# A change to a kernel

A Trainium2 kernel in raw Bass. Each change is traced through the code before it is run; then its result is given, and at the end why.

## The inputs

From the reference program:

~~~python
kernel_name = 'mk_flamingo_gated_d1_seqx_r8_8b3bd0'
~~~

The reference program's inputs, by name, type and shape:

~~~text
x: float32 [2, 256, 256]
ctx_512: float32 [2, 512, 64]
g_xattn: float32 [1]
g_ffn: float32 [1]
L0_xattn_Wq: float32 [256, 256]
L0_xattn_Wkv_expand: float32 [512, 64]
L0_xattn_Wout: float32 [256, 256]
L0_ffn_router_weight: float32 [64, 256]
L0_ffn_gate_up_proj: float32 [64, 256, 192]
L0_ffn_down_proj: float32 [64, 96, 256]
~~~

## The kernel

This version passes the check below. Parts that the changes do not touch are left out, as marked.

~~~python
from contextlib import ExitStack
import concourse.bass as bass
from concourse import mybir
ALU = mybir.AluOpType
ACT = mybir.ActivationFunctionType
AX = mybir.AxisListType
F32 = mybir.dt.float32
BF16 = mybir.dt.bfloat16
F32R = mybir.dt.float32r
U32 = mybir.dt.uint32
P = 128
B, S, H = 2, 256, 256
NH, HD, L = 16, 16, 64
E, I, TOPK, CAP = 64, 96, 8, 128
TILES = B * S // P
QT = S // P
KC = H // P
VW = HD + 1
HP = 32
HEADS = B * NH
EPS = 1e-5
BIG = 1e30
WORK = 4352
FAR = 16384
NO_TOKEN = 1024
IDS = 5
XE_RING = Y_RING = 4
UNROLL = 4
LOOKAHEAD = 8
EARLY = 40
CHUNK = 4
SCORES = 4
ROWS = TILES * TOPK
ADDS_FROM = EARLY + 4
TWO_ADDS_FROM = 56
# ... lines 36 to 39 left out
        self.static = isinstance(self.i, int)
    def plus(self, d):
        return Expert(self.i, self.slot + d)
    def from_(self, first):
        return not self.static or self.e >= first
    def exists(self):
        return not self.static or 0 <= self.e < E
def pipeline(eng, step):
    for s in range(-LOOKAHEAD, UNROLL):
        step(Expert(0, s), False)
    with eng.Fori(1, EARLY // UNROLL) as i:
        for u in range(UNROLL):
            step(Expert(i, u), False)
    for s in range(EARLY, EARLY + 2 * UNROLL):
        step(Expert(0, s), True)
    with eng.Fori(EARLY // UNROLL + 2, (E - LOOKAHEAD) // UNROLL) as i:
        for u in range(UNROLL):
            step(Expert(i, u), True)
    for s in range(E - LOOKAHEAD, E + 3):
        step(Expert(0, s), True)
def flamingo_moe(nc, x, ctx_kv, g_xattn, g_ffn, wq, wkv, wout, router, gate_up, down, out):
    with ExitStack() as stack:
        def sb(name, shape, dt=F32):
            return stack.enter_context(nc.sbuf_tensor(name, shape, dt))
        def sem(name):
            return stack.enter_context(nc.semaphore(name))
        bank = [stack.enter_context(nc.psum_tensor(f"bank{i}", [P, 512], F32)) for i in range(8)]
        xn2_dram = nc.dram_tensor("xn2_dram", (TILES * P, H), F32, kind="Internal").ap()
        ye_dram = nc.dram_tensor("ye_dram", (EARLY * CAP, H), F32, kind="Internal").ap()
        gate_w = sb("gate_w", [P, E, KC * 2 * I])
        down_w = sb("down_w", [I, E, H])
        x_sb = sb("x_sb", [P, TILES, H])
        xn = sb("xn", [P, TILES, H])
        ident = sb("ident", [P, P])
# ... lines 74 to 76 left out
        ones = sb("ones", [P, P], BF16)
        tokens = sb("tokens", [P, TILES * P])
        ids = sb("ids", [P, TILES, E, IDS], BF16)
        gates = sb("gates", [P, 2])
        tgates = sb("tgates", [P, 2])
        eps = sb("eps", [P, 1])
        stats = sb("stats", [P, TILES, 6])
        mv = sb("mv", [P, TILES, 2])
# ... lines 85 to 93 left out
        router_sb = sb("router_sb", [E, H])
        rT = sb("rT", [P, KC, E])
        expert_far = sb("expert_far", [P, EARLY])
        xe = sb("xe", [P, XE_RING, H])
# ... lines 98 to 100 left out
        work = sb("work", [P, WORK])
        def carver(tensor, words):
            used = [0]
            def take(n, dt=F32, parts=P):
                a = tensor[0:parts, used[0]:used[0] + n]
                used[0] += n
                assert used[0] <= words
                return a if dt == F32 else a.bitcast(dt)
            return take
        late = gate_w[:, EARLY:E, :].rearrange("p e n -> p (e n)")
        LATE = (E - EARLY) * KC * 2 * I
        take = carver(late, LATE)
        qT = take(4 * B * S).rearrange("p (g t) -> p g t", g=4)
        kT = take(4 * B * S).rearrange("p (g t) -> p g t", g=4)
        v_sb = take(TILES * NH * HP).rearrange("p (t h w) -> p t h w", t=TILES, w=HP)
        after_qkv = late[:, 4 * B * S * 2 + TILES * NH * HP:LATE]
        take = carver(after_qkv, 3072)
        xnT = take(KC * B * S).rearrange("p (k t) -> p k t", k=KC)
        wqT = take(KC * NH * HP).rearrange("p (k h d) -> p k h d", k=KC, d=HP)
        wkT = take(NH * HP, parts=L).rearrange("p (h d) -> p h d", d=HP)
        ctxT = take(B * S, parts=L)
        take = carver(after_qkv, 3072)
        score = [take(3 * P) for _ in range(SCORES)]
        probT = [take(3 * P) for _ in range(2)]
        take = carver(work, WORK)
        wq_sb = take(KC * H).rearrange("p (o i) -> p o i", o=KC)
        wkv_sb = take(4 * L).rearrange("p (r l) -> p r l", r=4)
        ctx_sb = take(TILES * L).rearrange("p (t l) -> p t l", t=TILES)
        wvT = take(H, parts=L)
        wout_sb = take(KC * H).rearrange("p (o i) -> p o i", o=KC)
        wout_pad = take(KC * NH * HP).rearrange("p (o h d) -> p o h d", o=KC, d=HP)
        woT = take(4 * H).rearrange("p (g n) -> p g n", g=4)
        take = carver(work, WORK)
        attT = take(4 * S).rearrange("p (g t) -> p g t", g=4)
        xn2T = [take(KC * P).rearrange("p (k t) -> p k t", k=KC) for _ in range(2)]
        take = carver(work, WORK)
# ... lines 137 to 152 left out
        C_EXPERTS = -(-ROWS * H // (KC * 2 * I))
        c_sb = gate_w[:, 0:C_EXPERTS, :].rearrange("p e n -> p (e n)")[:, 0:ROWS * H].rearrange(
            "p (r n) -> p r n", r=ROWS)
        x_in, wq_in, ctx_in, wkv_in, wout_in, router_in, gates_in = (
            sem(n) for n in ("x_in", "wq_in", "ctx_in", "wkv_in", "wout_in", "router_in", "gates_in"))
        gate_w_in, gate_w_late_in, down_w_in = sem("gate_w_in"), sem("gate_w_late_in"), sem("down_w_in")
        consts = sem("consts")
        turned = sem("turned")
        wqT_done, wkvT_done, ctxT_done, woT_done, rT_done = (
            sem(n) for n in ("wqT_done", "wkvT_done", "ctxT_done", "woT_done", "rT_done"))
        wout_padded = sem("wout_padded")
        xn_done, xnT_done = sem("xn_done"), sem("xnT_done")
        std_done, var_done = sem("std_done"), sem("var_done")
        k_mm, k_done, v_mm, v_done, q_mm, q_done = (
            sem(n) for n in ("k_mm", "k_done", "v_mm", "v_done", "q_mm", "q_done"))
        scored, masked, exped, probs_turned = (sem(n) for n in ("scored", "masked", "exped", "probs_turned"))
        inverted, scaled = sem("inverted"), sem("scaled")
        probT_act, probT_dve, pv_done = (sem(n) for n in ("probT_act", "probT_dve", "pv_done"))
# ... lines 171 to 184 left out
        c_cleared = sem("c_cleared")
        c_in = [sem(f"c_in{i}") for i in range(TILES)]
        added, out_done, stored = sem("added"), sem("out_done"), sem("stored")
        dve_step, act_step = sem("dve_step"), sem("act_step")
        n_consts = [0]
        x_tiles = x.rearrange("b (t p) h -> p (b t) h", p=P)
        out_tiles = out.rearrange("b (t p) h -> p (b t) h", p=P)
        block = stack.enter_context(nc.Block())
        @block.sync
        def _(sp):
            sp.dma_start(x_sb[:], x_tiles).then_inc(x_in, 16)
            sp.dma_start(wkv_sb, wkv.rearrange("(r p) l -> p r l", p=P)).then_inc(wkv_in, 16)
            for b in range(B):
                sp.dma_start(ctx_sb[:, QT * b:QT * b + QT, :],
                             ctx_kv[b, 0:S, :].rearrange("(t p) l -> p t l", p=P)).then_inc(ctx_in, 16)
            sp.dma_start(wq_sb, wq.rearrange("(o p) i -> p o i", p=P)).then_inc(wq_in, 16)
            sp.dma_start(gates[:, 0:1], g_xattn.partition_broadcast(P)).then_inc(gates_in, 16)
            sp.dma_start(gates[:, 1:2], g_ffn.partition_broadcast(P)).then_inc(gates_in, 16)
            sp.dma_start(wout_sb[:], wout.rearrange("(o p) i -> p o i", p=P)).then_inc(wout_in, 16)
            sp.dma_start(router_sb[:], router).then_inc(router_in, 16)
            def load_gate(e, signal):
                sp.dma_start(gate_w[:, e:e + CHUNK, :],
                             gate_up[e:e + CHUNK].rearrange("e (p c) f -> p e (c f)", c=KC)).then_inc(signal, 16)
            for e in range(0, E, CHUNK):
                if e < EARLY:
                    load_gate(e, gate_w_in)
                sp.dma_start(down_w[:, e:e + CHUNK, :],
                             down[e:e + CHUNK].rearrange("e i h -> i e h")).then_inc(down_w_in, 16)
            sp.wait_ge(pv_done, HEADS)
            for t in range(TILES):
                sp.wait_ge(xn2_done, t + 1)
                sp.dma_start(xn2_dram[t * P:t * P + P, :], xn[:, t, :]).then_inc(xn2_stored, 16)
            for e in range(EARLY, E, CHUNK):
                load_gate(e, gate_w_late_in)
            with sp.Fori(0, EARLY // UNROLL) as i:
                for u in range(UNROLL):
                    e = Expert(i, u)
                    sp.wait_ge(y_done, e.e + 1)
                    sp.dma_start(ye_dram.rearrange("(e s) h -> s e h", s=CAP)[:, bass.ds(e.e, 1), :]
                                 .rearrange("s a h -> s (a h)"), y_sb[u]).then_inc(y_out[u], 16)
            for t in range(TILES):
                sp.wait_ge(out_done, t + 1)
                sp.dma_start(out_tiles[:, t, :], xn[:, t, :]).then_inc(stored, 16)
            sp.wait_ge(stored, 16 * TILES)
        @block.gpsimd
        def _(pool):
            def const(ins):
                n_consts[0] += 1
                ins.then_inc(consts, 1)
            const(pool.memset(ident[:], 0.0))
            pool.wait_ge(consts, 1)
            const(pool.affine_select(out=ident[:], in_=ident[:], compare_op=ALU.not_equal, fill=1.0, base=0,
                                     pattern=[[-1, P]], channel_multiplier=1))
            const(pool.memset(wqT[:, :, :, HD:HP], 0.0))
            const(pool.memset(wkT[:, :, HD:HP], 0.0))
            const(pool.memset(v_sb[:, :, :, HD:HP], 0.0))
            const(pool.memset(wout_pad[:, :, :, HD:HP], 0.0))
            const(pool.memset(eps[:], EPS))
            const(pool.memset(mask[:], 0.0))
            pool.wait_ge(consts, n_consts[0])
            for c in (0, 2):
                const(pool.affine_select(out=mask[:, c * P:c * P + P], in_=mask[:, c * P:c * P + P],
                                         compare_op=ALU.is_ge, fill=BIG, base=0, pattern=[[-1, P]],
                                         channel_multiplier=1))
            pool.wait_ge(wout_in, 16)
            for o in range(KC):
                pool.tensor_copy(wout_pad[:, o, :, 0:HD],
                                 wout_sb[:, o, :].rearrange("p (h d) -> p h d", d=HD)).then_inc(wout_padded, 1)
            const(pool.memset(ones[:], 1.0))
            pool.wait_ge(consts, n_consts[0])
            const(pool.affine_select(out=earlier[:], in_=ones[:], compare_op=ALU.is_gt, fill=0.0, base=0,
                                     pattern=[[1, P]], channel_multiplier=-1))
            def count_up(out, pattern, base, per_partition):
                const(pool.iota(out, pattern=pattern, base=base, channel_multiplier=per_partition,
                                allow_small_or_imprecise_dtypes=True))
            count_up(slot1[:], [[1, P]], 1, 0)
            count_up(ids[:, :, :, 0], [[0, TILES], [0, E]], 0, 1)
            count_up(ids[:, :, :, 1], [[P, TILES], [0, E]], -NO_TOKEN, 0)
            count_up(tokens[:], [[1, TILES * P]], 0, 0)
            count_up(expert_far[:], [[-CAP, EARLY]], FAR, 0)
            const(pool.memset(xe[:], 0.0))
            pool.wait_ge(consts, n_consts[0])
            for n in range(HEADS):
                pool.wait_ge(inverted, n + 1)
                for qt, cols in enumerate((slice(0, P), slice(P, 3 * P))):
                    part = score[n % SCORES][:, cols]
                    pool.tensor_scalar(part, part, rrec[:, n, qt:qt + 1], 1.0, ALU.mult, ALU.mult).then_inc(scaled, 1)
            pool.wait_ge(xn2_stored, 16 * TILES)
            last_token, last_row = pool.to_reg(TILES * P - 1), pool.to_reg(EARLY * CAP - 1)
            def gather_tokens(e):
                pool.wait_ge(slots_done, e + 1)
                if e >= XE_RING:
                    pool.wait_ge(xe_turned, e - XE_RING + 1)
                pool.indirect_dma_start(
                    out=xe[:, e % XE_RING, :], out_offset=None, in_=xn2_dram,
                    in_offset=bass.IndirectOffsetOnAxis(ap=slot_token[:, e:e + 1], axis=0),
                    bounds_check=last_token, oob_is_err=False).then_inc(xe_in[e % XE_RING], 16)
            def gather_rows(c):
                if c == 0:
# ... lines 284 to 310 left out
        def _(pe):
            def turn_blocks(pairs, signal):
                for src, d in pairs:
                    k, m = src.shape
                    last = nc.tensor.transpose(d, src, ident[0:k, 0:k])
                last.then_inc(signal, 1)
            pe.wait_ge(consts, 2)
            pe.wait_ge(wkv_in, 16)
            turn_blocks([(wkv_sb[:, r, :], bank[1][0:L, r * P:r * P + P]) for r in range(4)], turned)
            pe.wait_ge(ctx_in, 32)
            turn_blocks([(ctx_sb[:, t, :], bank[2][0:L, t * P:t * P + P]) for t in range(TILES)], turned)
            pe.wait_ge(wq_in, 16)
            turn_blocks([(wq_sb[:, o, k * P:k * P + P], bank[0][:, (k * KC + o) * P:(k * KC + o + 1) * P])
                               for k in range(KC) for o in range(KC)], turned)
            pe.wait_ge(wkvT_done, 2)
            pe.wait_ge(ctxT_done, 1)
            pe.wait_ge(consts, n_consts[0])
            for g in range(4):
                nc.tensor.matmul(bank[4 + g][:], wkT[:, 4 * g:4 * g + 4, :].rearrange("p h d -> p (h d)"), ctxT,
                                 start=True, stop=True).then_inc(k_mm, 1)
            pe.wait_ge(xn_done, TILES)
            for k in range(KC):
                if k == 0:
                    pe.wait_ge(ctxT_done, 1)
                turn_blocks([(xn[:, t, k * P:k * P + P], bank[2 + k][:, t * P:t * P + P])
                                   for t in range(TILES)], turned)
            pe.wait_ge(wqT_done, 1)
            for t in range(TILES):
                last = nc.tensor.matmul(bank[t // 2][:, (t % 2) * H:(t % 2) * H + H], ctxT[:, t * P:t * P + P], wvT,
                                        start=True, stop=True)
                if t % 2:
                    last.then_inc(v_mm, 1)
            pe.wait_ge(xnT_done, KC)
            for g in range(4):
                pe.wait_ge(k_done, g + 1)
                for k in range(KC):
                    last = nc.tensor.matmul(bank[4 + g][:],
                                            wqT[:, k, 4 * g:4 * g + 4, :].rearrange("p h d -> p (h d)"),
                                            xnT[:, k, :], start=(k == 0), stop=(k == KC - 1))
                last.then_inc(q_mm, 1)
            pe.wait_ge(wout_padded, KC)
            pe.wait_ge(v_done, 2)
            for o in range(KC):
                turn_blocks([(wout_pad[:, o, 4 * g:4 * g + 4, :].rearrange("p h d -> p (h d)"),
                              bank[o][:, g * P:g * P + P]) for g in range(4)], turned)
            pe.wait_ge(router_in, 16)
            turn_blocks([(router_sb[:, k * P:k * P + P], bank[2][:, k * E:k * E + E]) for k in range(KC)], turned)
            pe.wait_ge(woT_done, KC)
            pe.wait_ge(rT_done, 1)
            pe.wait_ge(q_done, 4)
            def scores(n):
                b, h = n // NH, n % NH
                g, j = h // 4, h % 4
                rows = slice(HP * j, HP * j + HD)
                if n >= 4:
                    pe.wait_ge(masked, 2 * (n - 3))
                nc.tensor.matmul(bank[j][:, 0:P], qT[rows, g, b * S:b * S + P], kT[rows, g, b * S:b * S + P],
                                 start=True, stop=True)
                nc.tensor.matmul(bank[j][:, P:3 * P], qT[rows, g, b * S + P:b * S + S], kT[rows, g, b * S:b * S + S],
                                 start=True, stop=True).then_inc(scored, 1)
            def turn_probs(n):
                pe.wait_ge(scaled, 2 * n + 2)
                if n >= 2:
                    pe.wait_ge(probT_act if n % 2 == 0 else probT_dve, (n - 2) // 2 + 1)
                for c in range(3):
                    last = nc.tensor.transpose(bank[4 + n % 2][:, c * P:c * P + P],
                                               score[n % SCORES][:, c * P:c * P + P], ident[:])
                last.then_inc(probs_turned, 1)
            def turn_of(group):
                return group + (group > QT * 2)
# ... lines 381 to 397 left out
            def project(b):
                pe.wait_ge(attT_done, 4 * (b + 1))
                for qt in range(QT):
                    for g in range(4):
                        last = nc.tensor.matmul(bank[7][:, qt * H:qt * H + H], attT[:, g, qt * P:qt * P + P],
                                                woT[:, g, :], start=(g == 0), stop=(g == 3))
                last.then_inc(projected, 1)
# ... lines 405 to 411 left out
                if i - 4 == NH + 1:
                    project(0)
            project(1)
            pe.wait_ge(masked, 2 * HEADS)
            for t in range(TILES):
                pe.wait_ge(xn2_done, t + 1)
                turn_blocks([(xn[:, t, k * P:k * P + P], bank[t][:, k * P:k * P + P]) for k in range(KC)],
# ... lines 419 to 428 left out
                    last = nc.tensor.matmul(bank[7][:, t * E:t * E + E], earlier[:] if q == t else ones[:],
                                            rselb[:, q, :], start=(q == 0), stop=(q == t))
            last.then_inc(counted, 1)
            pe.wait_ge(gate_w_in, 16 * (EARLY // CHUNK))
            pe.wait_ge(down_w_in, 16 * (E // CHUNK))
            def step(s, late_part):
                if s.static and s.e == EARLY:
                    pe.wait_ge(gate_w_late_in, 16 * ((E - EARLY) // CHUNK))
                a = s.plus(LOOKAHEAD - 1)
                if a.exists():
                    pe.wait_ge(onehot_done, a.e + 1)
# ... lines 440 to 480 left out
                if a.exists():
# ... lines 482 to 486 left out
                    w = down_w[:, bass.ds(a.e, 1), :].rearrange("p a n -> p (a n)")
                    nc.tensor.matmul(bank[2][:, 0:H], hT[a.slot % 2], w, start=True, stop=True).then_inc(y_mm, 1)
                a = s.plus(-1)
                if a.exists():
                    pe.wait_ge(hid_done, a.e + 1)
                    if a.from_(1):
                        pe.wait_ge(hT_done, a.e)
                    nc.tensor.transpose(bank[5][0:I, 0:P], hid[a.slot % 2], ident[:]).then_inc(hid_turned, 1)
            pipeline(pe, step)
        @block.scalar
        def _(act):
            copy = nc.scalar.copy
            act.wait_ge(turned, 2)
            copy(ctxT, bank[2][0:L, :]).then_inc(ctxT_done, 1)
            act.wait_ge(consts, n_consts[0])
            act.wait_ge(var_done, 1)
            nc.scalar.activation(std[:], mv[:, :, 1], ACT.Sqrt, bias=eps[:]).then_inc(std_done, 1)
            for g in range(4):
                if g % 2:
                    act.wait_ge(k_mm, g + 1)
                    copy(kT[:, g, :], bank[4 + g][:]).then_inc(act_step, 1)
                    act.wait_ge(act_step, g // 2 + 1)
                    act.wait_ge(k_done, g)
                    nc.scalar.sem_inc(k_done, 1)
            act.wait_ge(turned, 5)
            copy(xnT[:, 1, :], bank[3][:]).then_inc(xnT_done, 1)
            act.wait_ge(v_mm, 2)
            for t in (2, 3):
                last = copy(v_sb[:, t, :, 0:HD], bank[1][:, (t % 2) * H:(t % 2) * H + H]
                            .rearrange("p (h d) -> p h d", d=HD))
            last.then_inc(v_done, 1)
            for g in (1, 3):
                act.wait_ge(q_mm, g + 1)
                copy(qT[:, g, :], bank[4 + g][:]).then_inc(q_done, 1)
            for o in range(KC):
                act.wait_ge(turned, 6 + o)
                copy(woT[:, :, o * P:o * P + P], bank[o][:].rearrange("p (g n) -> p g n", g=4)).then_inc(woT_done, 1)
            act.wait_ge(turned, 6 + KC)
            copy(rT[:].rearrange("p k n -> p (k n)"), bank[2][:, 0:KC * E]).then_inc(rT_done, 1)
            act.wait_ge(gates_in, 32)
            nc.scalar.activation(tgates[:], gates[:], ACT.Tanh).then_inc(tanh_done, 1)
            for i in range(HEADS + 5):
                if i < HEADS:
                    for qt in range(QT):
                        act.wait_ge(masked, 2 * i + qt + 1)
                        part = score[i % SCORES][:, 0:P] if qt == 0 else score[i % SCORES][:, P:3 * P]
                        nc.scalar.activation(part, part, ACT.Exp, bias=rmin[:, i, qt:qt + 1], scale=-1.0,
# ... lines 534 to 556 left out
            def step(s, late_part):
                a = s
                if a.exists():
                    act.wait_ge(gu_mm, a.e + 1)
                    if a.from_(2):
                        act.wait_ge(hid_done, a.e - 1)
                    nc.scalar.activation(sil[a.slot % 2], bank[3 + a.slot % 2][:, 0:I], ACT.Silu).then_inc(silu_done, 1)
                a = s.plus(-2)
                if a.exists():
                    act.wait_ge(y_mm, a.e + 1)
                    w = slot_weight[:, bass.ds(a.e, 1)]
                    if late_part and a.from_(EARLY):
                        if a.from_(EARLY + 1):
                            act.wait_ge(scattered, a.e - EARLY)
                        nc.scalar.activation(y_high[:], bank[2][:, 0:H], ACT.Copy, scale=w).then_inc(y_high_done, 1)
                    else:
                        if a.from_(Y_RING):
                            act.wait_ge(y_out[a.slot], a.i * 16)
                        nc.scalar.activation(y_sb[a.slot], bank[2][:, 0:H], ACT.Copy, scale=w).then_inc(y_done, 1)
                a = s.plus(-1)
                if a.exists():
                    act.wait_ge(hid_turned, a.e + 1)
                    if a.from_(2):
                        act.wait_ge(y_mm, a.e - 1)
                    copy(hT[a.slot % 2], bank[5][0:I, 0:P]).then_inc(hT_done, 1)
            pipeline(act, step)
        @block.vector
        def _(dve):
            v = nc.vector
            steps = [0]
            def then(ins):
                steps[0] += 1
                ins.then_inc(dve_step, 1)
                dve.wait_ge(dve_step, steps[0])
            dve.wait_ge(consts, n_consts[0])
            dve.wait_ge(x_in, 16)
            for t in range(TILES):
                then(v.bn_stats(stats[:, t, :], x_sb[:, t, :]))
            for t in range(TILES):
                last = v.bn_aggr(mv[:, t, :], stats[:, t, :])
            last.then_inc(var_done, 1)
            dve.wait_ge(turned, 1)
            v.tensor_copy(wkT[:, :, 0:HD], bank[1][0:L, 0:H].rearrange("p (h d) -> p h d", d=HD)).then_inc(wkvT_done, 1)
            v.tensor_copy(wvT, bank[1][0:L, H:2 * H]).then_inc(wkvT_done, 1)
            dve.wait_ge(std_done, 1)
            then(v.reciprocal(rstd[:], std[:]))
            for t in range(TILES):
                v.tensor_scalar(xn[:, t, :], x_sb[:, t, :], mv[:, t, 0:1], rstd[:, t:t + 1],
                                ALU.subtract, ALU.mult).then_inc(xn_done, 1)
            dve.wait_ge(turned, 3)
            for k in range(KC):
                last = v.tensor_scalar(wqT[:, k, :, 0:HD],
                                       bank[0][:, k * H:k * H + H].rearrange("p (h d) -> p h d", d=HD),
                                       -float(HD) ** -0.5, None, ALU.mult)
                if k == 0:
                    then(last)
            last.then_inc(wqT_done, 1)
            for g in range(4):
                if g % 2 == 0:
                    dve.wait_ge(k_mm, g + 1)
                    if g:
                        dve.wait_ge(k_done, g)
                    v.tensor_copy(kT[:, g, :], bank[4 + g][:]).then_inc(k_done, 1)
            dve.wait_ge(turned, 4)
            v.tensor_copy(xnT[:, 0, :], bank[2][:]).then_inc(xnT_done, 1)
            dve.wait_ge(v_mm, 1)
            for t in (0, 1):
                last = v.tensor_copy(v_sb[:, t, :, 0:HD], bank[0][:, (t % 2) * H:(t % 2) * H + H]
                                     .rearrange("p (h d) -> p h d", d=HD))
                if t == 0:
                    then(last)
            last.then_inc(v_done, 1)
            for g in (0, 2):
                dve.wait_ge(q_mm, g + 1)
                v.tensor_copy(qT[:, g, :], bank[4 + g][:]).then_inc(q_done, 1)
            def mask_scores(n):
                dve.wait_ge(scored, n + 1)
                if n >= SCORES:
                    dve.wait_ge(probs_turned, n - SCORES + 1)
                for qt, cols in enumerate((slice(0, P), slice(P, 3 * P))):
                    v.tensor_tensor_reduce(score[n % SCORES][:, cols], bank[n % 4][:, cols], mask[:, cols], 1.0, BIG,
                                           ALU.add, ALU.min, rmin[:, n, qt:qt + 1]).then_inc(masked, 1)
# ... lines 639 to 653 left out
                if b == B - 1:
                    last.then_inc(var_done, 1)
            dve.wait_ge(tanh_done, 1)
            for i in range(HEADS + 3):
                if i < HEADS:
                    mask_scores(i)
                n = i - 1
# ... lines 661 to 664 left out
                if 0 <= n < HEADS and n % 2 == 1:
                    dve.wait_ge(probs_turned, n + 1)
                    if n >= 2:
                        dve.wait_ge(pv_done, n - 1)
                    v.tensor_copy(probT[1], bank[5][:, 0:3 * P]).then_inc(probT_dve, 1)
                if i == NH + 6:
# ... lines 671 to 677 left out
            def over_experts(a):
                return a.unsqueeze(2).broadcast_to([P, TILES, E])
# ... lines 680 to 724 left out
            def step(s, late_part):
                a = s.plus(LOOKAHEAD)
                if a.exists():
                    if a.from_(2):
                        dve.wait_ge(slots_mm, a.e - 1)
                    for t in range(TILES):
                        last = v.tensor_scalar(onehot[a.slot % 2][:, t, :], slot1[:],
                                               place1[:].rearrange("p t e -> p (t e)")[:, bass.ds(a.e + t * E, 1)],
                                               None, ALU.is_equal)
                    last.then_inc(onehot_done, 1)
                a = s.plus(LOOKAHEAD - 1)
                if a.exists():
                    dve.wait_ge(slots_mm, a.e + 1)
                    v.tensor_scalar(slot_token[:, bass.ds(a.e, 1)], bank[0][:, 0:1], float(NO_TOKEN),
                                    bank[0][:, 1:2], ALU.add, ALU.add)
                    v.tensor_reduce(slot_weight[:, bass.ds(a.e, 1)], bank[0][:, 2:IDS], AX.X,
                                    ALU.add).then_inc(slots_done, 1)
                if s.static and s.e == -2:
                    find_rows()
                a = s.plus(1)
                if a.exists():
                    dve.wait_ge(xe_turned, a.e + 1)
                    if a.from_(2):
                        dve.wait_ge(gu_mm, a.e - 1)
                    v.tensor_copy(xeT[a.slot % 2].rearrange("p k t -> p (k t)"),
                                  bank[1][:, 0:KC * P]).then_inc(xeT_done, 1)
                a = s
                if a.exists():
                    dve.wait_ge(silu_done, a.e + 1)
                    if a.from_(2):
                        dve.wait_ge(hid_turned, a.e - 1)
                    v.tensor_tensor(hid[a.slot % 2], sil[a.slot % 2], bank[3 + a.slot % 2][:, I:2 * I],
                                    ALU.mult).then_inc(hid_done, 1)
                a = s.plus(-2)
                if late_part and a.exists() and a.from_(EARLY):
                    if a.from_(EARLY + 1):
                        dve.wait_ge(scattered, a.e - EARLY)
                    v.tensor_scalar(scatter[:], tokens[:], slot_token[:, bass.ds(a.e, 1)], None,
                                    ALU.is_equal).then_inc(scatter_done, 1)
                    dve.wait_ge(y_high_done, a.e - (EARLY - 1))
                    v.scalar_tensor_tensor(out=y_low[:], in0=bank[2][:, 0:H], scalar=slot_weight[:, bass.ds(a.e, 1)],
                                           in1=y_high[:].bitcast(F32), op0=ALU.mult,
                                           op1=ALU.subtract).then_inc(y_low_done, 1)
                if s.static and s.e < ADDS_FROM:
                    return
                if late_part:
                    if s.static and s.e >= TWO_ADDS_FROM:
                        c = TWO_ADDS_FROM - ADDS_FROM + 2 * (s.e - TWO_ADDS_FROM)
                        for n in (c, c + 1):
                            if n < ROWS:
                                add_rows(Expert(0, n))
                    else:
                        add_rows(s.plus(-ADDS_FROM))
# ... lines 778 to 783 left out
_INS = ['x', 'ctx_512', 'g_xattn', 'g_ffn', 'L0_xattn_Wq', 'L0_xattn_Wkv_expand', 'L0_xattn_Wout',
        'L0_ffn_router_weight', 'L0_ffn_gate_up_proj', 'L0_ffn_down_proj']
_OUTS = [((B, S, H), 'float32')]
def kernel(**inputs):
# ... lines 788 to 793 left out
    for name in _INS:
        a = _np.ascontiguousarray(inputs[name])
        arrays[f"in_{name}_dram"] = a
        args.append(nc.dram_tensor(f"in_{name}_dram", a.shape, _mybir.dt.from_np(a.dtype), kind="ExternalInput").ap())
    for i, (shape, dtype) in enumerate(_OUTS):
        dt = _mybir.dt.from_np(_np.dtype(dtype))
        args.append(nc.dram_tensor(f"out_{i}_dram", shape, dt, kind="ExternalOutput").ap())
# ... lines 801 to 805 left out
~~~

## The check

Each version is built for the chip and then run in the instruction-level simulator with its race detector on. The run must end, and the outputs must be finite and agree with the reference within bounds. A version can fail by a data race, a semaphore race, a deadlock, NaN or inf, wrong values, a read of memory that it has not written, or a refusal by the build. The simulator fills memory that was never written with NaN and refuses most reads of bytes that still belong to an earlier tile. The race detector takes semaphore waits and drains, with what follows from them, as order. Queue order serves between TensorE's matmuls and transposes, except in the row-tile case below; on another engine it does not order a compute instruction's write after an earlier compute instruction's read, whatever the distance. It also counts as data races, when nothing orders them, two engines on one PSUM bank and 32-partition quadrant, reads included; two matmuls from different row tiles of one tiling mode into one bank and quadrant; and two Pool instructions in which different Q7 cores both read or both write the same 16 partitions, the cores being counted from each operand's start partition. A wait on an engine's compute instruction covers its earlier compute instructions. Most reads of SBUF or PSUM bytes last written under another tensor's name are refused, padding included.

## Change 1, to the kernel above

~~~diff
--- before.py
+++ after.py
@@ -15,8 +15,9 @@
 TILES = B * S // P
 QT = S // P
 KC = H // P
-VW = HD + 1
 HP = 32
+GROUPS = NH * HD // P
+RESERVED = 32
 HEADS = B * NH
 EPS = 1e-5
 BIG = 1e30
@@ -44,10 +45,14 @@
         return not self.static or self.e >= first
     def exists(self):
         return not self.static or 0 <= self.e < E
-def pipeline(eng, step):
+def pipeline(eng, step, before_reserved=lambda: None):
     for s in range(-LOOKAHEAD, UNROLL):
         step(Expert(0, s), False)
-    with eng.Fori(1, EARLY // UNROLL) as i:
+    with eng.Fori(1, RESERVED // UNROLL) as i:
+        for u in range(UNROLL):
+            step(Expert(i, u), False)
+    before_reserved()
+    with eng.Fori(RESERVED // UNROLL, EARLY // UNROLL) as i:
         for u in range(UNROLL):
             step(Expert(i, u), False)
     for s in range(EARLY, EARLY + 2 * UNROLL):
@@ -78,6 +83,7 @@
         tokens = sb("tokens", [P, TILES * P])
         ids = sb("ids", [P, TILES, E, IDS], BF16)
         gates = sb("gates", [P, 2])
+        head_rows = sb("head_rows", [P, P // HD])
         tgates = sb("tgates", [P, 2])
         eps = sb("eps", [P, 1])
         stats = sb("stats", [P, TILES, 6])
@@ -107,29 +113,36 @@
                 assert used[0] <= words
                 return a if dt == F32 else a.bitcast(dt)
             return take
-        late = gate_w[:, EARLY:E, :].rearrange("p e n -> p (e n)")
-        LATE = (E - EARLY) * KC * 2 * I
-        take = carver(late, LATE)
-        qT = take(4 * B * S).rearrange("p (g t) -> p g t", g=4)
-        kT = take(4 * B * S).rearrange("p (g t) -> p g t", g=4)
+        def carver(tensor, words):
+            used = [0]
+            def take(n, dt=F32, parts=P):
+                a = tensor[0:parts, used[0]:used[0] + n]
+                used[0] += n
+                assert used[0] <= words
+                return a if dt == F32 else a.bitcast(dt)
+            return take
+        take = carver(gate_w[:, RESERVED:E, :].rearrange("p e n -> p (e n)"), (E - RESERVED) * KC * 2 * I)
+        qT = take(GROUPS * B * S).rearrange("p (g t) -> p g t", g=GROUPS)
+        kT = take(NH * B * S).rearrange("p (h t) -> p h t", h=NH)
         v_sb = take(TILES * NH * HP).rearrange("p (t h w) -> p t h w", t=TILES, w=HP)
-        after_qkv = late[:, 4 * B * S * 2 + TILES * NH * HP:LATE]
-        take = carver(after_qkv, 3072)
         xnT = take(KC * B * S).rearrange("p (k t) -> p k t", k=KC)
-        wqT = take(KC * NH * HP).rearrange("p (k h d) -> p k h d", k=KC, d=HP)
-        wkT = take(NH * HP, parts=L).rearrange("p (h d) -> p h d", d=HP)
+        take = carver(xe[:].rearrange("p r n -> p (r n)"), XE_RING * H)
+        wqT = take(KC * H).rearrange("p (k n) -> p k n", k=KC)
         ctxT = take(B * S, parts=L)
-        take = carver(after_qkv, 3072)
-        score = [take(3 * P) for _ in range(SCORES)]
-        probT = [take(3 * P) for _ in range(2)]
         take = carver(work, WORK)
         wq_sb = take(KC * H).rearrange("p (o i) -> p o i", o=KC)
         wkv_sb = take(4 * L).rearrange("p (r l) -> p r l", r=4)
         ctx_sb = take(TILES * L).rearrange("p (t l) -> p t l", t=TILES)
-        wvT = take(H, parts=L)
         wout_sb = take(KC * H).rearrange("p (o i) -> p o i", o=KC)
         wout_pad = take(KC * NH * HP).rearrange("p (o h d) -> p o h d", o=KC, d=HP)
+        wkT = take(H, parts=L)
+        wvT = take(H, parts=L)
+        take(H)
         woT = take(4 * H).rearrange("p (g n) -> p g n", g=4)
+        take = carver(work, WORK)
+        take(4 * S)
+        score = [take(3 * P) for _ in range(SCORES)]
+        probT = [take(3 * P) for _ in range(2)]
         take = carver(work, WORK)
         attT = take(4 * S).rearrange("p (g t) -> p g t", g=4)
         xn2T = [take(KC * P).rearrange("p (k t) -> p k t", k=KC) for _ in range(2)]
@@ -156,15 +169,15 @@
         x_in, wq_in, ctx_in, wkv_in, wout_in, router_in, gates_in = (
             sem(n) for n in ("x_in", "wq_in", "ctx_in", "wkv_in", "wout_in", "router_in", "gates_in"))
         gate_w_in, gate_w_late_in, down_w_in = sem("gate_w_in"), sem("gate_w_late_in"), sem("down_w_in")
-        consts = sem("consts")
+        ident_built, eps_built, v_padded, consts = sem("ident_built"), sem("eps_built"), sem("v_padded"), sem("consts")
+        heads_built, k_act, k_dve = sem("heads_built"), sem("k_act"), sem("k_dve")
         turned = sem("turned")
         wqT_done, wkvT_done, ctxT_done, woT_done, rT_done = (
             sem(n) for n in ("wqT_done", "wkvT_done", "ctxT_done", "woT_done", "rT_done"))
         wout_padded = sem("wout_padded")
         xn_done, xnT_done = sem("xn_done"), sem("xnT_done")
         std_done, var_done = sem("std_done"), sem("var_done")
-        k_mm, k_done, v_mm, v_done, q_mm, q_done = (
-            sem(n) for n in ("k_mm", "k_done", "v_mm", "v_done", "q_mm", "q_done"))
+        k_mm, v_mm, v_done, q_mm, q_done = sem("k_mm"), sem("v_mm"), sem("v_done"), sem("q_mm"), sem("q_done")
         scored, masked, exped, probs_turned = (sem(n) for n in ("scored", "masked", "exped", "probs_turned"))
         inverted, scaled = sem("inverted"), sem("scaled")
         probT_act, probT_dve, pv_done = (sem(n) for n in ("probT_act", "probT_dve", "pv_done"))
@@ -185,7 +198,7 @@
         c_cleared = sem("c_cleared")
         c_in = [sem(f"c_in{i}") for i in range(TILES)]
         added, out_done, stored = sem("added"), sem("out_done"), sem("stored")
-        dve_step, act_step = sem("dve_step"), sem("act_step")
+        dve_step = sem("dve_step")
         n_consts = [0]
         x_tiles = x.rearrange("b (t p) h -> p (b t) h", p=P)
         out_tiles = out.rearrange("b (t p) h -> p (b t) h", p=P)
@@ -206,7 +219,7 @@
                 sp.dma_start(gate_w[:, e:e + CHUNK, :],
                              gate_up[e:e + CHUNK].rearrange("e (p c) f -> p e (c f)", c=KC)).then_inc(signal, 16)
             for e in range(0, E, CHUNK):
-                if e < EARLY:
+                if e < RESERVED:
                     load_gate(e, gate_w_in)
                 sp.dma_start(down_w[:, e:e + CHUNK, :],
                              down[e:e + CHUNK].rearrange("e i h -> i e h")).then_inc(down_w_in, 16)
@@ -214,7 +227,7 @@
             for t in range(TILES):
                 sp.wait_ge(xn2_done, t + 1)
                 sp.dma_start(xn2_dram[t * P:t * P + P, :], xn[:, t, :]).then_inc(xn2_stored, 16)
-            for e in range(EARLY, E, CHUNK):
+            for e in range(RESERVED, E, CHUNK):
                 load_gate(e, gate_w_late_in)
             with sp.Fori(0, EARLY // UNROLL) as i:
                 for u in range(UNROLL):
@@ -231,27 +244,31 @@
             def const(ins):
                 n_consts[0] += 1
                 ins.then_inc(consts, 1)
-            const(pool.memset(ident[:], 0.0))
-            pool.wait_ge(consts, 1)
-            const(pool.affine_select(out=ident[:], in_=ident[:], compare_op=ALU.not_equal, fill=1.0, base=0,
-                                     pattern=[[-1, P]], channel_multiplier=1))
-            const(pool.memset(wqT[:, :, :, HD:HP], 0.0))
-            const(pool.memset(wkT[:, :, HD:HP], 0.0))
-            const(pool.memset(v_sb[:, :, :, HD:HP], 0.0))
+            pool.memset(ident[:], 0.0).then_inc(ident_built, 1)
+            pool.wait_ge(ident_built, 1)
+            pool.affine_select(out=ident[:], in_=ident[:], compare_op=ALU.not_equal, fill=1.0, base=0,
+                               pattern=[[-1, P]], channel_multiplier=1).then_inc(ident_built, 1)
+            pool.memset(head_rows[:], 1.0).then_inc(heads_built, 1)
+            pool.wait_ge(heads_built, 1)
+            pool.affine_select(out=head_rows[:], in_=head_rows[:], compare_op=ALU.is_ge, fill=0.0, base=0,
+                               pattern=[[-HD, P // HD]], channel_multiplier=1).then_inc(heads_built, 1)
+            pool.wait_ge(heads_built, 2)
+            pool.affine_select(out=head_rows[:], in_=head_rows[:], compare_op=ALU.is_ge, fill=0.0, base=HD - 1,
+                               pattern=[[HD, P // HD]], channel_multiplier=-1).then_inc(heads_built, 1)
+            pool.memset(eps[:], EPS).then_inc(eps_built, 1)
+            pool.memset(v_sb[:, :, :, HD:HP], 0.0).then_inc(v_padded, 1)
             const(pool.memset(wout_pad[:, :, :, HD:HP], 0.0))
-            const(pool.memset(eps[:], EPS))
+            pool.wait_ge(wout_in, 16)
+            for o in range(KC):
+                pool.tensor_copy(wout_pad[:, o, :, 0:HD],
+                                 wout_sb[:, o, :].rearrange("p (h d) -> p h d", d=HD)).then_inc(wout_padded, 1)
             const(pool.memset(mask[:], 0.0))
+            const(pool.memset(ones[:], 1.0))
             pool.wait_ge(consts, n_consts[0])
             for c in (0, 2):
                 const(pool.affine_select(out=mask[:, c * P:c * P + P], in_=mask[:, c * P:c * P + P],
                                          compare_op=ALU.is_ge, fill=BIG, base=0, pattern=[[-1, P]],
                                          channel_multiplier=1))
-            pool.wait_ge(wout_in, 16)
-            for o in range(KC):
-                pool.tensor_copy(wout_pad[:, o, :, 0:HD],
-                                 wout_sb[:, o, :].rearrange("p (h d) -> p h d", d=HD)).then_inc(wout_padded, 1)
-            const(pool.memset(ones[:], 1.0))
-            pool.wait_ge(consts, n_consts[0])
             const(pool.affine_select(out=earlier[:], in_=ones[:], compare_op=ALU.is_gt, fill=0.0, base=0,
                                      pattern=[[1, P]], channel_multiplier=-1))
             def count_up(out, pattern, base, per_partition):
@@ -262,13 +279,14 @@
             count_up(ids[:, :, :, 1], [[P, TILES], [0, E]], -NO_TOKEN, 0)
             count_up(tokens[:], [[1, TILES * P]], 0, 0)
             count_up(expert_far[:], [[-CAP, EARLY]], FAR, 0)
-            const(pool.memset(xe[:], 0.0))
-            pool.wait_ge(consts, n_consts[0])
             for n in range(HEADS):
                 pool.wait_ge(inverted, n + 1)
                 for qt, cols in enumerate((slice(0, P), slice(P, 3 * P))):
                     part = score[n % SCORES][:, cols]
                     pool.tensor_scalar(part, part, rrec[:, n, qt:qt + 1], 1.0, ALU.mult, ALU.mult).then_inc(scaled, 1)
+            pool.wait_ge(pv_done, HEADS)
+            const(pool.memset(xe[:], 0.0))
+            pool.wait_ge(consts, n_consts[0])
             pool.wait_ge(xn2_stored, 16 * TILES)
             last_token, last_row = pool.to_reg(TILES * P - 1), pool.to_reg(EARLY * CAP - 1)
             def gather_tokens(e):
@@ -314,59 +332,55 @@
                     k, m = src.shape
                     last = nc.tensor.transpose(d, src, ident[0:k, 0:k])
                 last.then_inc(signal, 1)
-            pe.wait_ge(consts, 2)
+            pe.wait_ge(ident_built, 2)
             pe.wait_ge(wkv_in, 16)
             turn_blocks([(wkv_sb[:, r, :], bank[1][0:L, r * P:r * P + P]) for r in range(4)], turned)
             pe.wait_ge(ctx_in, 32)
             turn_blocks([(ctx_sb[:, t, :], bank[2][0:L, t * P:t * P + P]) for t in range(TILES)], turned)
             pe.wait_ge(wq_in, 16)
             turn_blocks([(wq_sb[:, o, k * P:k * P + P], bank[0][:, (k * KC + o) * P:(k * KC + o + 1) * P])
-                               for k in range(KC) for o in range(KC)], turned)
+                         for k in range(KC) for o in range(KC)], turned)
             pe.wait_ge(wkvT_done, 2)
             pe.wait_ge(ctxT_done, 1)
-            pe.wait_ge(consts, n_consts[0])
-            for g in range(4):
-                nc.tensor.matmul(bank[4 + g][:], wkT[:, 4 * g:4 * g + 4, :].rearrange("p h d -> p (h d)"), ctxT,
-                                 start=True, stop=True).then_inc(k_mm, 1)
-            pe.wait_ge(xn_done, TILES)
-            for k in range(KC):
-                if k == 0:
-                    pe.wait_ge(ctxT_done, 1)
-                turn_blocks([(xn[:, t, k * P:k * P + P], bank[2 + k][:, t * P:t * P + P])
-                                   for t in range(TILES)], turned)
+            for g in range(GROUPS):
+                nc.tensor.matmul(bank[4 + g][:], wkT[:, g * P:g * P + P], ctxT, start=True, stop=True).then_inc(k_mm, 1)
+            pe.wait_ge(router_in, 16)
+            turn_blocks([(router_sb[:, k * P:k * P + P], bank[3][:, k * E:k * E + E]) for k in range(KC)], turned)
             pe.wait_ge(wqT_done, 1)
             for t in range(TILES):
                 last = nc.tensor.matmul(bank[t // 2][:, (t % 2) * H:(t % 2) * H + H], ctxT[:, t * P:t * P + P], wvT,
                                         start=True, stop=True)
                 if t % 2:
                     last.then_inc(v_mm, 1)
-            pe.wait_ge(xnT_done, KC)
-            for g in range(4):
-                pe.wait_ge(k_done, g + 1)
-                for k in range(KC):
-                    last = nc.tensor.matmul(bank[4 + g][:],
-                                            wqT[:, k, 4 * g:4 * g + 4, :].rearrange("p h d -> p (h d)"),
-                                            xnT[:, k, :], start=(k == 0), stop=(k == KC - 1))
-                last.then_inc(q_mm, 1)
+            pe.wait_ge(xn_done, TILES)
+            pe.wait_ge(rT_done, 1)
+            for k in range(KC):
+                turn_blocks([(xn[:, t, k * P:k * P + P], bank[2 + k][:, t * P:t * P + P])
+                             for t in range(TILES)], turned)
             pe.wait_ge(wout_padded, KC)
             pe.wait_ge(v_done, 2)
             for o in range(KC):
                 turn_blocks([(wout_pad[:, o, 4 * g:4 * g + 4, :].rearrange("p h d -> p (h d)"),
                               bank[o][:, g * P:g * P + P]) for g in range(4)], turned)
-            pe.wait_ge(router_in, 16)
-            turn_blocks([(router_sb[:, k * P:k * P + P], bank[2][:, k * E:k * E + E]) for k in range(KC)], turned)
+            pe.wait_ge(xnT_done, KC)
+            for g in range(GROUPS):
+                for k in range(KC):
+                    last = nc.tensor.matmul(bank[6 + g][:], wqT[:, k, g * P:g * P + P], xnT[:, k, :],
+                                            start=(k == 0), stop=(k == KC - 1))
+                last.then_inc(q_mm, 1)
             pe.wait_ge(woT_done, KC)
-            pe.wait_ge(rT_done, 1)
-            pe.wait_ge(q_done, 4)
+            pe.wait_ge(k_act, NH // 2)
+            pe.wait_ge(k_dve, NH // 2)
+            pe.wait_ge(q_done, GROUPS)
+            pe.wait_ge(v_padded, 1)
             def scores(n):
                 b, h = n // NH, n % NH
-                g, j = h // 4, h % 4
-                rows = slice(HP * j, HP * j + HD)
+                g, j = h // (NH // GROUPS), n % 4
                 if n >= 4:
                     pe.wait_ge(masked, 2 * (n - 3))
-                nc.tensor.matmul(bank[j][:, 0:P], qT[rows, g, b * S:b * S + P], kT[rows, g, b * S:b * S + P],
+                nc.tensor.matmul(bank[j][:, 0:P], qT[:, g, b * S:b * S + P], kT[:, h, b * S:b * S + P],
                                  start=True, stop=True)
-                nc.tensor.matmul(bank[j][:, P:3 * P], qT[rows, g, b * S + P:b * S + S], kT[rows, g, b * S:b * S + S],
+                nc.tensor.matmul(bank[j][:, P:3 * P], qT[:, g, b * S + P:b * S + S], kT[:, h, b * S:b * S + S],
                                  start=True, stop=True).then_inc(scored, 1)
             def turn_probs(n):
                 pe.wait_ge(scaled, 2 * n + 2)
@@ -412,6 +426,7 @@
                 if i - 4 == NH + 1:
                     project(0)
             project(1)
+            pe.wait_ge(consts, n_consts[0])
             pe.wait_ge(masked, 2 * HEADS)
             for t in range(TILES):
                 pe.wait_ge(xn2_done, t + 1)
@@ -429,11 +444,9 @@
                     last = nc.tensor.matmul(bank[7][:, t * E:t * E + E], earlier[:] if q == t else ones[:],
                                             rselb[:, q, :], start=(q == 0), stop=(q == t))
             last.then_inc(counted, 1)
-            pe.wait_ge(gate_w_in, 16 * (EARLY // CHUNK))
+            pe.wait_ge(gate_w_in, 16 * (RESERVED // CHUNK))
             pe.wait_ge(down_w_in, 16 * (E // CHUNK))
             def step(s, late_part):
-                if s.static and s.e == EARLY:
-                    pe.wait_ge(gate_w_late_in, 16 * ((E - EARLY) // CHUNK))
                 a = s.plus(LOOKAHEAD - 1)
                 if a.exists():
                     pe.wait_ge(onehot_done, a.e + 1)
@@ -492,37 +505,32 @@
                     if a.from_(1):
                         pe.wait_ge(hT_done, a.e)
                     nc.tensor.transpose(bank[5][0:I, 0:P], hid[a.slot % 2], ident[:]).then_inc(hid_turned, 1)
-            pipeline(pe, step)
+            pipeline(pe, step, lambda: pe.wait_ge(gate_w_late_in, 16 * ((E - RESERVED) // CHUNK)))
         @block.scalar
         def _(act):
             copy = nc.scalar.copy
             act.wait_ge(turned, 2)
             copy(ctxT, bank[2][0:L, :]).then_inc(ctxT_done, 1)
-            act.wait_ge(consts, n_consts[0])
+            act.wait_ge(eps_built, 1)
             act.wait_ge(var_done, 1)
             nc.scalar.activation(std[:], mv[:, :, 1], ACT.Sqrt, bias=eps[:]).then_inc(std_done, 1)
-            for g in range(4):
-                if g % 2:
-                    act.wait_ge(k_mm, g + 1)
-                    copy(kT[:, g, :], bank[4 + g][:]).then_inc(act_step, 1)
-                    act.wait_ge(act_step, g // 2 + 1)
-                    act.wait_ge(k_done, g)
-                    nc.scalar.sem_inc(k_done, 1)
-            act.wait_ge(turned, 5)
+            act.wait_ge(heads_built, 3)
+            act.wait_ge(k_mm, 2)
+            for h in range(NH // 2, NH):
+                nc.scalar.activation(kT[:, h, :], bank[5][:], ACT.Copy,
+                                     scale=head_rows[:, h % (P // HD):h % (P // HD) + 1]).then_inc(k_act, 1)
+            act.wait_ge(turned, 4)
+            copy(rT[:].rearrange("p k n -> p (k n)"), bank[3][:, 0:KC * E]).then_inc(rT_done, 1)
+            act.wait_ge(v_mm, 2)
+            copy(v_sb[:, QT:2 * QT, :, 0:HD],
+                 bank[1][:].rearrange("p (t h d) -> p t h d", t=QT, d=HD)).then_inc(v_done, 1)
+            act.wait_ge(turned, 6)
             copy(xnT[:, 1, :], bank[3][:]).then_inc(xnT_done, 1)
-            act.wait_ge(v_mm, 2)
-            for t in (2, 3):
-                last = copy(v_sb[:, t, :, 0:HD], bank[1][:, (t % 2) * H:(t % 2) * H + H]
-                            .rearrange("p (h d) -> p h d", d=HD))
-            last.then_inc(v_done, 1)
-            for g in (1, 3):
-                act.wait_ge(q_mm, g + 1)
-                copy(qT[:, g, :], bank[4 + g][:]).then_inc(q_done, 1)
             for o in range(KC):
-                act.wait_ge(turned, 6 + o)
+                act.wait_ge(turned, 7 + o)
                 copy(woT[:, :, o * P:o * P + P], bank[o][:].rearrange("p (g n) -> p g n", g=4)).then_inc(woT_done, 1)
-            act.wait_ge(turned, 6 + KC)
-            copy(rT[:].rearrange("p k n -> p (k n)"), bank[2][:, 0:KC * E]).then_inc(rT_done, 1)
+            act.wait_ge(q_mm, 2)
+            copy(qT[:, 1, :], bank[7][:]).then_inc(q_done, 1)
             act.wait_ge(gates_in, 32)
             nc.scalar.activation(tgates[:], gates[:], ACT.Tanh).then_inc(tanh_done, 1)
             for i in range(HEADS + 5):
@@ -588,7 +596,6 @@
                 steps[0] += 1
                 ins.then_inc(dve_step, 1)
                 dve.wait_ge(dve_step, steps[0])
-            dve.wait_ge(consts, n_consts[0])
             dve.wait_ge(x_in, 16)
             for t in range(TILES):
                 then(v.bn_stats(stats[:, t, :], x_sb[:, t, :]))
@@ -596,7 +603,7 @@
                 last = v.bn_aggr(mv[:, t, :], stats[:, t, :])
             last.then_inc(var_done, 1)
             dve.wait_ge(turned, 1)
-            v.tensor_copy(wkT[:, :, 0:HD], bank[1][0:L, 0:H].rearrange("p (h d) -> p h d", d=HD)).then_inc(wkvT_done, 1)
+            v.tensor_copy(wkT, bank[1][0:L, 0:H]).then_inc(wkvT_done, 1)
             v.tensor_copy(wvT, bank[1][0:L, H:2 * H]).then_inc(wkvT_done, 1)
             dve.wait_ge(std_done, 1)
             then(v.reciprocal(rstd[:], std[:]))
@@ -604,31 +611,19 @@
                 v.tensor_scalar(xn[:, t, :], x_sb[:, t, :], mv[:, t, 0:1], rstd[:, t:t + 1],
                                 ALU.subtract, ALU.mult).then_inc(xn_done, 1)
             dve.wait_ge(turned, 3)
-            for k in range(KC):
-                last = v.tensor_scalar(wqT[:, k, :, 0:HD],
-                                       bank[0][:, k * H:k * H + H].rearrange("p (h d) -> p h d", d=HD),
-                                       -float(HD) ** -0.5, None, ALU.mult)
-                if k == 0:
-                    then(last)
-            last.then_inc(wqT_done, 1)
-            for g in range(4):
-                if g % 2 == 0:
-                    dve.wait_ge(k_mm, g + 1)
-                    if g:
-                        dve.wait_ge(k_done, g)
-                    v.tensor_copy(kT[:, g, :], bank[4 + g][:]).then_inc(k_done, 1)
-            dve.wait_ge(turned, 4)
+            v.tensor_scalar(wqT.rearrange("p k n -> p (k n)"), bank[0][:], -float(HD) ** -0.5, None,
+                            ALU.mult).then_inc(wqT_done, 1)
+            dve.wait_ge(heads_built, 3)
+            dve.wait_ge(k_mm, 1)
+            for h in range(NH // 2):
+                v.tensor_scalar(kT[:, h, :], bank[4][:], head_rows[:, h:h + 1], None, ALU.mult).then_inc(k_dve, 1)
+            dve.wait_ge(v_mm, 1)
+            v.tensor_copy(v_sb[:, 0:QT, :, 0:HD],
+                          bank[0][:].rearrange("p (t h d) -> p t h d", t=QT, d=HD)).then_inc(v_done, 1)
+            dve.wait_ge(turned, 5)
             v.tensor_copy(xnT[:, 0, :], bank[2][:]).then_inc(xnT_done, 1)
-            dve.wait_ge(v_mm, 1)
-            for t in (0, 1):
-                last = v.tensor_copy(v_sb[:, t, :, 0:HD], bank[0][:, (t % 2) * H:(t % 2) * H + H]
-                                     .rearrange("p (h d) -> p h d", d=HD))
-                if t == 0:
-                    then(last)
-            last.then_inc(v_done, 1)
-            for g in (0, 2):
-                dve.wait_ge(q_mm, g + 1)
-                v.tensor_copy(qT[:, g, :], bank[4 + g][:]).then_inc(q_done, 1)
+            dve.wait_ge(q_mm, 1)
+            v.tensor_copy(qT[:, 0, :], bank[6][:]).then_inc(q_done, 1)
             def mask_scores(n):
                 dve.wait_ge(scored, n + 1)
                 if n >= SCORES:
@@ -654,6 +649,7 @@
                 if b == B - 1:
                     last.then_inc(var_done, 1)
             dve.wait_ge(tanh_done, 1)
+            dve.wait_ge(consts, n_consts[0])
             for i in range(HEADS + 3):
                 if i < HEADS:
                     mask_scores(i)
~~~

### Trace

1. Hunks in order.
- Constants: `VW` removed; `GROUPS = 2`, `RESERVED = 32`.
- `pipeline`: first loop split into `Fori(1, 8)`, `before_reserved()`, `Fori(8, 10)`.
- New `head_rows` [128, 8].
- Carving: `qT`, `kT` (16 heads), `v_sb`, `xnT` in `gate_w[:, 32:64]`; `wqT`, `ctxT` in `xe`; `wkT`, `wvT`, `score`, `probT` in `work`.
- Semaphores: `ident_built`, `eps_built`, `v_padded`, `heads_built`, `k_act`, `k_dve` added; `k_done`, `act_step` removed.
- SP: early gate loads stop at 32, late loads start at 32.
- Pool: constants reordered; `memset(xe)` moved after the scaling loop, behind `pv_done`.
- PE: K into banks 4, 5; router into bank 3; Q into banks 6, 7; scores over 128 rows; `consts` wait moved after `project(1)`; late-gate wait moved to `before_reserved`.
- ACT and DVE: masked `kT` copies, new `turned` counts; DVE `consts` wait moved to just before the head loop.

2. Carving sums, in words. `gate_w[32:64]` holds 32 × 384 = 12288. Taken: 1024 + 8192 + 2048 + 1024 = 12288, an exact fit. `xe` holds 1024: `wqT` 512 + `ctxT` 512. `work`, first carving: `wq_sb` 0–512, `wkv_sb` 512–768, `ctx_sb` 768–1024, `wout_sb` 1024–1536, `wout_pad` 1536–2560, `wkT` 2560–2816, `wvT` 2816–3072, gap to 3328, `woT` 3328–4352. Second carving: `score` 1024–2560, `probT` 2560–3328; `attT` 0–1024. All asserts hold. SBUF grows by 32 bytes per partition; the total cannot be formed, since lines 74–76, 85–93 and 98–100 are left out.

3. Is `score` written over live `wout_sb` or `wout_pad`? The first write is in `mask_scores(0)` after `scored >= 1`, from a PE matmul issued after the `wout_pad` transposes, which sit behind `pe.wait_ge(wout_padded, KC)`. That wait also covers Pool's earlier pad memset. `probT` overlays `wkT` and `wvT`, whose PE readers precede `probs_turned`. Both overlays are ordered.

4. `turned` counts: wkv 1, ctx 2, wq 3, router 4, xn 5 and 6, wout 7 and 8. ACT waits 2 (`ctxT`), 4 (`rT`, bank 3), 6 (`xnT[:, 1]`, bank 3), 7 + o (`woT`). DVE waits 1, 3, 5 (bank 2). Each matches its producer. Bank reuse: V into bank 0 follows `wqT_done`, bank 1 follows `wkvT_done`; xn into bank 2 follows `ctxT_done`, bank 3 follows `rT_done`; wout into banks 0, 1 follows `v_done >= 2`. Scores in banks 0–3 follow `woT_done` and `xnT_done`; probability transposes into banks 4, 5 follow `k_act`, `k_dve` at 8. DVE reads bank 4 while ACT reads bank 5: different banks. No PSUM clash shows in this phase.

5. Values. `head_rows[p, j]` starts at 1, keeps p − 16j ≥ 0, then 15 + 16j − p ≥ 0, giving 1 on rows 16j..16j+15. `kT[:, h]` is bank 4 + h // 8 times column h % 8, and `g = h // 8` selects the same rows of `qT`. For h = 9: bank 5, column 1, rows 16–31, feature 144–159. The full contraction yields that head's product. `n % 4` equals `h % 4`. `eps` is covered by `eps_built`, `v_sb` padding by `v_padded`. The arithmetic agrees with the old layout.

6. Late gate weights. SP writes experts 32–63 after `pv_done >= 32`, which follows all reads of `qT`, `kT`, `v_sb`. Eight DMAs give 128, and PE waits 128 before step 32. The gate read lies in lines 440–480, left out; ACT's `gu_mm >= a.e + 1` at `a = s` is only a hint of its offset, so this is not settled.

7. The `consts` count. `n_consts` is a Python counter read while tracing. Pool's `const` calls, in order: `wout_pad` pad 1, `mask` 2, `ones` 3 (its own wait reads 3), two mask selects 5, `earlier` 6, five `count_up` 11, `memset(xe[:], 0.0)` 12. The Pool block is printed before the PE, ACT and DVE blocks, and the passing kernel relies on those blocks reading the final total. Unless lines 284–310 add more, they read 12; more would only raise it. So `dve.wait_ge(consts, n_consts[0])` needs increment 12.

8. Where does increment 12 now come from? Pool's order is:
- `for n in range(HEADS): pool.wait_ge(inverted, n + 1)` and the scaling,
- `pool.wait_ge(pv_done, HEADS)`,
- `const(pool.memset(xe[:], 0.0))`.
In the passing kernel this memset came before the scaling loop. Now `consts` stays at 11 until the whole attention phase has finished.

9. Where does DVE wait? The lines read `dve.wait_ge(tanh_done, 1)`, `dve.wait_ge(consts, n_consts[0])`, then `for i in range(HEADS + 3)` with `mask_scores(i)`. `mask_scores` holds the only printed increment of `masked`. Can attention finish without it? Run by hand:
- DVE finishes `qT[:, 0]`, passes `tanh_done`, and stops at `consts >= 12` with the value at most 11; `masked` is 0.
- ACT at i = 0 stops at `act.wait_ge(masked, 1)`.
- PE issues `scores(0..3)` at most; `scores(4)` needs `masked >= 2`, and `turn_probs(0)` needs `scaled >= 2`.
- Pool at n = 0 stops at `inverted >= 1`. The producer of `inverted` is in lines left out, but the cycle does not need it: Pool must also pass `pv_done >= 32`, and DVE's own copy into `probT[1]` with its `probT_dve` increment lies inside the blocked loop, while `turn_probs(3)` waits `probT_dve >= 1`.
- SP stops at `pv_done >= HEADS`.
The cycle is DVE → `consts` 12 → Pool memset → `pv_done` 32 → PE attention → `masked` → DVE. It holds on every schedule.

10. PE's wait `pe.wait_ge(consts, n_consts[0])` after `project(1)` also needs 12; there it follows the values matmuls, so it alone would be satisfiable. It is never reached.

11. Could anything fail before the stall? The `xe` memset overwrites `wqT` and `ctxT` only after `pv_done`, ordered behind their PE readers. New operands: DVE reads one PSUM tensor with an fp32 pointer scalar, ACT uses Copy with a pointer scale, matmuls are 128 × 128 with at most 512 columns. Carved views share their parent tensor's name. The removed `VW` could be used in lines left out; the printed lines have no use of it. The three `head_rows` instructions are separated by waits at 1 and 2. Nothing printed faults earlier.

12. Weighing. Steps 2–5 and 11 close the layout, bank and value suspicions; step 6 is open but lies after attention. Steps 7–9 give a wait cycle that is certain on every schedule, met at the start of the head loop. The forecast is a deadlock, with DVE held at `consts >= 12` and Pool held before the `xe` memset.

Verdict before the run: it deadlocks (chance of passing: 2 in 100).

### Result

The version deadlocked.

~~~text
DeadlockException: Deadlock detected!
simulate(): machine quiescent with 65 timeline(s) still parked — deadlock:
  core 0 I-186: parked on SemWait { wait: SyncWait { sync_type: semaphore, id: 137, ant_name: Some("inverted"), wait_mode: sem_ge_imm, wait_value: Some(1), wait_reg: None }, receive_overhead_ns: 35 }
  core 0 I-2607: parked on SemWait { wait: SyncWait { sync_type: semaphore, id: 134, ant_name: Some("masked"), wait_mode: sem_ge_imm, wait_value: Some(1), wait_reg: None }, receive_overhead_ns: 8 }
[cut]
~~~

## Trying a fix

Step 9 found this cycle. `inverted` with wait value 1 is Pool at n = 0, and `masked` with wait value 1 is ACT at i = 0. The repair must take the `xe` memset out of the `consts` total that DVE awaits, so it gets its own semaphore.

~~~diff
--- before.py
+++ after.py
@@ -172,4 +172,5 @@
         ident_built, eps_built, v_padded, consts = sem("ident_built"), sem("eps_built"), sem("v_padded"), sem("consts")
         heads_built, k_act, k_dve = sem("heads_built"), sem("k_act"), sem("k_dve")
+        xe_cleared = sem("xe_cleared")
         turned = sem("turned")
         wqT_done, wkvT_done, ctxT_done, woT_done, rT_done = (
@@ -286,6 +287,6 @@
                     pool.tensor_scalar(part, part, rrec[:, n, qt:qt + 1], 1.0, ALU.mult, ALU.mult).then_inc(scaled, 1)
             pool.wait_ge(pv_done, HEADS)
-            const(pool.memset(xe[:], 0.0))
-            pool.wait_ge(consts, n_consts[0])
+            pool.memset(xe[:], 0.0).then_inc(xe_cleared, 1)
+            pool.wait_ge(xe_cleared, 1)
             pool.wait_ge(xn2_stored, 16 * TILES)
             last_token, last_row = pool.to_reg(TILES * P - 1), pool.to_reg(EARLY * CAP - 1)
~~~

The printed total of `consts` becomes 11, all reached before Pool's head loop, so DVE can start `mask_scores`. The memset stays behind `pv_done`, and Pool waits `xe_cleared` before any gather, which orders later `xe` readers through `xe_in`. One semaphore is added and no SBUF. The main risk is a second fault hidden by the deadlock, in the left-out carving of `work` or the left-out expert lines. The printed orders look sound, so a pass is likely. Chance of passing: 84 in 100.

The patched version passed the check.

The run confirms that the wait cycle was the only fault the check meets. The patched version was not run on a chip. The patch cures the fault: it takes the `xe` clear out of the `consts` total and keeps the clear behind `pv_done`, with the gathers behind `xe_cleared`. It gives up nothing of the change beyond one more semaphore. The risk that the forecast saw in left-out lines did not appear. The increments of `pv_done` and the waits on `xe_in`, on which the patch's ordering rests, also stand in left-out lines; the pass in the simulator is what supports them.

## Why change 1 failed

The rule comes from the code: `n_consts[0]` is a Python counter, so a wait traced after the Pool block asks for the final total, and every engine that waits on it depends on the last counted instruction. In the original kernel the `xe` memset came before the scaling loop, so the total needed nothing from attention.

A chip would hang too (not run): the cycle is in the kernel's own waits, and the Trainium skill, "Debugging Trainium Hangs", names unsatisfiable semaphore waits as a cause of hangs.

The trace in hindsight. Steps 7 to 9 decided it: the count of 12, the memset behind `pv_done`, and DVE's wait before `mask_scores`.

Step 11 is false in "matmuls are 128 × 128": the K and V matmuls contract over `L` = 64 partitions, since `wkT`, `wvT` and `ctxT` are taken with `parts=L`.

Steps 6, 9, 10 and 11 rested on left-out lines for what increments `pv_done`. The patched version differs only in the `xe` clear, so in the simulator it settles the late-gate doubt of step 6, the SBUF total of step 2 and the removal of `VW`. The runs showed no second fault.

To carry over. When an instruction counted through a Python counter such as `n_consts` is moved later, recount the final total. Then check, for each wait on that total, that the moved increment needs nothing that comes after that wait. PE's wait after `project(1)` meets this; DVE's wait before the head loop does not.
